# A change to a kernel

A Trainium2 kernel in Tile for eight cores. Each change is traced through the code before it is run; then its result is given, and at the end why.

## The inputs

From the reference program:

~~~python
kernel_name = 'mk_xattn_ffn_d2_seqx_r4_66ac8f'
~~~

The reference program's inputs, by name, type and shape, before any split over the cores:

~~~text
x: bfloat16 [2, 1024, 256]
ctx_1024: bfloat16 [2, 64, 256]
L0_xattn_W_q: bfloat16 [256, 256]
L0_xattn_W_k: bfloat16 [256, 256]
L0_xattn_W_v: bfloat16 [256, 256]
L0_xattn_W_fc: bfloat16 [256, 256]
L0_ffn_gate_w: bfloat16 [8, 256]
L0_ffn_experts_gate_up: bfloat16 [8, 704, 256]
L0_ffn_experts_down: bfloat16 [8, 256, 352]
L0_ffn_shared_gate_w: bfloat16 [704, 256]
L0_ffn_shared_up_w: bfloat16 [704, 256]
L0_ffn_shared_down_w: bfloat16 [256, 704]
L0_ffn_shared_expert_gate_w: bfloat16 [1, 256]
L1_xattn_Wq: bfloat16 [256, 256]
L1_xattn_bq: bfloat16 [256]
L1_xattn_Wk: bfloat16 [256, 256]
L1_xattn_bk: bfloat16 [256]
L1_xattn_Wv: bfloat16 [256, 256]
L1_xattn_bv: bfloat16 [256]
L1_xattn_Wo: bfloat16 [256, 256]
L1_xattn_bo: bfloat16 [256]
L1_ffn_Wr: bfloat16 [8, 256]
L1_ffn_A: bfloat16 [8, 64, 256]
L1_ffn_Bw: bfloat16 [8, 256, 64]
~~~

## The kernel

This version passes the check below.

~~~python
from concourse import mybir
import concourse.bass as bass
from concourse.masks import make_identity
from concourse.replica_groups import CoreAddress, get_dma_mask_from_physical, logical_to_physical_core_id
AF = mybir.ActivationFunctionType
OP = mybir.AluOpType
BF = mybir.dt.bfloat16
F32 = mybir.dt.float32
AX = mybir.AxisListType
ET = mybir.EngineType
D = 256
E = 8
NI = 704
LNEXP = "natural_log_exp_and_others"
def input_shard_spec():
    return {
        "x": ("core_a", ("core_b", "hbm"), None),
        "ctx_1024": ("core_a", None, None),
    }
def kernel(tc, ins, outs):
    nc = tc.nc
    with (
        tc.sbuf_pool(name="w", bufs=1) as W,
        tc.sbuf_pool(name="t", bufs=2) as T,
        tc.psum_pool(name="big", bufs=5) as PB,
        tc.psum_pool(name="sm", bufs=2) as PS,
        tc.psum_pool(name="acc", bufs=1) as PA,
        tc.manual_schedule(engines={ET.PE, ET.Activation, ET.DVE, ET.Pool, ET.SP}),
    ):
        Kern(tc, ins, outs, W, T, PB, PS, PA).run()
class Kern:
    def __init__(self, tc, ins, outs, W, T, PB, PS, PA):
        self.tc, self.nc, self.ins, self.out = tc, tc.nc, ins, outs[0]
        self.W, self.T, self.PB, self.PS, self.PA = W, T, PB, PS, PA
    def sm(self, shape, dt=F32):
        return self.PS.tile(shape, dt, name="sm", tag="sm")
    def big(self, shape, dt=F32):
        return self.PB.tile(shape, dt, name="big", tag="b")
    def loads(self):
        nc, W, ins = self.nc, self.W, self.ins
        act, sp, pool, dve = nc.scalar, nc.sync, nc.gpsimd, nc.vector
        self.x0 = [W.tile([128, D], BF, name=f"x0_{t}") for t in range(2)]
        for t in range(2):
            act.dma_start(out=self.x0[t][:], in_=ins["x"][0, 128 * t:128 * t + 128, :])
        act.preload_act_table_set(LNEXP)
        self.ctxT = W.tile([128, 2, 64], BF, name="ctxT")
        sp.dma_start_transpose(out=self.ctxT[:], in_=ins["ctx_1024"][0])
        def wT(name, key):
            t = W.tile([128, 2, 256], BF, name=name)
            sp.dma_start_transpose(out=t[:], in_=ins[key][:, :])
            return t
        self.wk0 = wT("wk0", "L0_xattn_W_k")
        self.wq0 = wT("wq0", "L0_xattn_W_q")
        self.wv0 = wT("wv0", "L0_xattn_W_v")
        self.wo0 = wT("wo0", "L0_xattn_W_fc")
        self.warm = W.tile([128, 512], BF, name="warm")
        dve.memset(self.warm[:], 0.0)
        self.eps = W.tile([128, 1], F32, name="eps")
        dve.memset(self.eps[:], 1e-5)
        self.ident = W.tile([128, 128], BF, name="ident")
        make_identity(nc, self.ident[:])
        self.identf = W.tile([128, 128], F32, name="identf")
        make_identity(nc, self.identf[:])
        bsel = W.tile([128, 8, 2], F32, name="bsel")
        dve.memset(bsel[:], 0.0)
        dve.memset(bsel[0:1, 0:4, 0:1], 1.0)
        dve.memset(bsel[0:1, 4:8, 1:2], 1.0)
        self.e0 = W.tile([128, 2, 128], F32, name="e0")
        dve.tensor_copy(self.e0[:].unsqueeze(1), bsel[:, bass.ds(self.pid, 1), :].unsqueeze(3).broadcast_to([128, 1, 2, 128]))
        hm = W.tile([128, 8], BF, name="hmask")
        pool.memset(hm[:], 0.25)
        pool.affine_select(out=hm[:], in_=hm[:], compare_op=OP.is_ge, fill=0.0, base=0, pattern=[[-16, 8]], channel_multiplier=1)
        pool.affine_select(out=hm[:], in_=hm[:], compare_op=OP.is_ge, fill=0.0, base=15, pattern=[[16, 8]], channel_multiplier=-1)
        self.hm = hm
        self.mask2 = W.tile([128, 2], F32, name="mask2")
        dve.reduce_sum(self.mask2[:], hm[:].rearrange("p (j a) -> p a j", a=2), AX.X)
        self.sel4 = W.tile([128, 4], BF, name="sel4")
        dve.reduce_max(self.sel4[:], hm[:].rearrange("p (j a) -> p j a", a=2), AX.X)
        self.ones4 = W.tile([4, 1], BF, name="ones4")
        dve.memset(self.ones4[:], 1.0)
        self.vbd = []
        for l in range(2):
            vbd = W.tile([128, 8, 34], BF, name=f"vbd{l}")
            pool.memset(vbd[:], 0.0)
            pool.memset(vbd[0:64, :, 32:33], 1.0)
            pool.memset(vbd[64:128, :, 33:34], 1.0)
            self.vbd.append(vbd)
        gw = W.tile([9, 256], BF, name="gw")
        pool.dma_start(out=gw[0:8, :], in_=ins["L0_ffn_gate_w"][:, :])
        pool.dma_start(out=gw[8:9, :], in_=ins["L0_ffn_shared_expert_gate_w"][:, :])
        self.gw = gw
        self.sele = W.tile([128, 9 * 128], BF, name="sele")
        pool.memset(self.sele[:], 1.0)
        pool.affine_select(out=self.sele[:], in_=self.sele[:], compare_op=OP.is_ge, fill=0.0, base=0, pattern=[[1, 9 * 128]], channel_multiplier=-128)
        pool.affine_select(out=self.sele[:], in_=self.sele[:], compare_op=OP.is_ge, fill=0.0, base=127, pattern=[[-1, 9 * 128]], channel_multiplier=128)
        self.wTt = W.tile([128, 256], BF, name="wTt")
        dve.memset(self.wTt[:], 0.0)
        self.guT = W.tile([128, 2, E * NI], BF, name="guT")
        self.sgT = W.tile([128, 2, NI], BF, name="sgT")
        self.suT = W.tile([128, 2, NI], BF, name="suT")
        self.edT = [W.tile([128, 2, 512], BF, name=f"edT{i}") for i in range(4)]
        self.edL = [W.tile([128, 1, 1024], BF, name=f"edL{i}") for i in range(2)]
        self.sdT = W.tile([128, 5, 256], BF, name="sdT")
        self.sdL = W.tile([128, 1, 256], BF, name="sdL")
        gu_flat = ins["L0_ffn_experts_gate_up"].rearrange("e i f -> (e i) f")
        ed_flat = ins["L0_ffn_experts_down"].rearrange("e h i -> (e h) i")
        def gu(e, n):
            sp.dma_start_transpose(out=self.guT[:, :, e * NI:(e + n) * NI], in_=gu_flat[e * NI:(e + n) * NI, :])
        def ed(i):
            sp.dma_start_transpose(out=self.edT[i][:], in_=ed_flat[i * 512:(i + 1) * 512, 0:256])
        def edl(i):
            sp.dma_start_transpose(out=self.edL[i][:], in_=ed_flat[i * 1024:(i + 1) * 1024, 224:352])
        gu(0, 1), gu(1, 1), gu(2, 2), ed(0), edl(0), gu(4, 2), ed(1), gu(6, 2), ed(2)
        sp.dma_start_transpose(out=self.sgT[:], in_=ins["L0_ffn_shared_gate_w"][:, :])
        sp.dma_start_transpose(out=self.suT[:], in_=ins["L0_ffn_shared_up_w"][:, :])
        edl(1), ed(3)
        sp.dma_start_transpose(out=self.sdT[:], in_=ins["L0_ffn_shared_down_w"][:, 0:640])
        sp.dma_start_transpose(out=self.sdL[:], in_=ins["L0_ffn_shared_down_w"][:, 576:704])
    def loads1(self):
        nc, W, ins = self.nc, self.W, self.ins
        pool = nc.gpsimd
        def ld(name, shape, src):
            t = W.tile(shape, BF, name=name)
            pool.dma_start(out=t[:], in_=src)
            return t
        def wN(name, key):
            return ld(name, [128, 2, 256], ins[key][:, :].rearrange("(c p) o -> p c o", p=128))
        self.wk1 = wN("wk1", "L1_xattn_Wk")
        self.wv1 = wN("wv1", "L1_xattn_Wv")
        self.wq1 = wN("wq1", "L1_xattn_Wq")
        self.wo1 = wN("wo1", "L1_xattn_Wo")
        self.bq = ld("bq", [128, 2], ins["L1_xattn_bq"][:].rearrange("(c p) -> p c", p=128))
        self.bv = ld("bv", [128, 256], ins["L1_xattn_bv"][:].partition_broadcast(128))
        self.bo = ld("bo", [128, 256], ins["L1_xattn_bo"][:].partition_broadcast(128))
        self.wr = ld("wr", [8, 256], ins["L1_ffn_Wr"][:, :])
        self.An = ld("An", [128, 4, 256], ins["L1_ffn_A"].rearrange("(c e) r f -> (e r) c f", e=2))
        self.Bn = W.tile([128, 2, E, 64], BF, name="Bn")
        for c in range(2):
            pool.dma_start(out=self.Bn[:, c], in_=ins["L1_ffn_Bw"].rearrange("e (c p) r -> c p e r", p=128)[c])
        self.every = [W.tile([128, 7, 256], BF, name=f"every{t}") for t in range(2)]
        self.y = [W.tile([128, D], BF, name=f"y{t}") for t in range(2)]
        for t in range(2):
            pool.memset(self.every[t][:], 0.0)
        self.cen = W.tile([128, 2, 256], BF, name="cen")
        pool.memset(self.cen[:], -1.0 / D)
        for c in range(2):
            pool.affine_select(out=self.cen[:, c], in_=self.cen[:, c], compare_op=OP.not_equal, fill=1.0 - 1.0 / D, base=128 * c, pattern=[[-1, 256]], channel_multiplier=1)
        for i in range(2):
            pool.memset(self.edL[i][0:32], 0.0)
    def warmup(self, n):
        p = self.PA.tile([128, 512], F32, name="wrm", tag="acc")
        for _ in range(n):
            self.nc.tensor.matmul(p[:], self.warm[:, 0:128], self.warm[:], start=True, stop=True)
    def ctx_prep(self):
        dve, W = self.nc.vector, self.W
        ctxT = self.ctxT
        cm = W.tile([128, 2], F32, name="cm")
        dve.reduce_sum(cm[:], ctxT[:], AX.X)
        self.ctxc = W.tile([128, 2, 64], BF, name="ctxc")
        dve.scalar_tensor_tensor(self.ctxc[:], cm[:].unsqueeze(2).broadcast_to([128, 2, 64]), -1.0 / 64, ctxT[:], OP.mult, OP.add)
        self.ctxT2 = W.tile([128, 2, 2, 64], BF, name="ctxT2")
        dve.tensor_copy(self.ctxT2[:], ctxT[:].unsqueeze(2).broadcast_to([128, 2, 2, 64]))
    def ctx_k(self, l, wk):
        pe, dve = self.nc.tensor, self.nc.vector
        kp = self.sm([128, 2, 64])
        for c in range(2):
            for f in range(2):
                pe.matmul(kp[:, c], wk[:, f, 128 * c:128 * c + 128], self.ctxc[:, f, :], start=f == 0, stop=f == 1)
        kb = self.W.tile([128, 2, 2, 64], BF, name=f"kb{l}")
        dve.tensor_tensor(
            kb[:],
            kp[:].unsqueeze(2).broadcast_to([128, 2, 2, 64]),
            self.mask2[:].unsqueeze(1).unsqueeze(3).broadcast_to([128, 2, 2, 64]),
            OP.mult,
        )
        return kb
    def ctx_v(self, l, wv, bv):
        pe, dve, act = self.nc.tensor, self.nc.vector, self.nc.scalar
        vbd = self.vbd[l]
        vp = self.sm([128, 256])
        for f in range(2):
            pe.matmul(vp[:], self.ctxT2[:, f].rearrange("p a k -> p (a k)"), wv[:, f, :], start=f == 0, stop=f == 1)
        vv = vp[:].rearrange("p (t d) -> p t d", d=32)
        for a in range(2):
            r, cs = slice(64 * a, 64 * a + 64), slice(16 * a, 16 * a + 16)
            if bv is None:
                dve.tensor_copy(vbd[r, :, cs], vv[r, :, cs])
            else:
                bb = bv[:].rearrange("p (t d) -> p t d", d=32)
                dve.tensor_tensor(vbd[r, :, cs], vv[r, :, cs], bb[r, :, cs], OP.add)
        return vbd
    def ln_dve(self, S, x, again=False):
        dve, T = self.nc.vector, self.T
        S["x"] = x
        st = T.tile([128, 6], F32, name="st")
        if not again:
            S["mv"] = T.tile([128, 2], F32, name="mv")
        dve.bn_stats(st[:], x)
        dve.bn_aggr(S["mv"][:], st[:])
    def ln_act(self, S, again=False):
        act, T = self.nc.scalar, self.T
        ls = T.tile([128, 1], F32, name="ls")
        if not again:
            S["rs"] = T.tile([128, 1], F32, name="rs", bufs=4)
        rs = S["rs"]
        act.activation(ls[:], S["mv"][:, 1:2], AF.Ln, bias=self.eps[:])
        act.activation(rs[:], ls[:], AF.Exp, scale=-0.5)
    def ln_apply(self, S, name):
        xl = S["xl"] = self.T.tile([128, D], BF, name=name)
        self.nc.vector.tensor_scalar(xl[:], S["x"], S["mv"][:, 0:1], S["rs"][:], OP.subtract, OP.mult)
    def transpose2(self, x, name, eng):
        p = self.sm([128, 2, 128], BF)
        for c in range(2):
            self.nc.tensor.transpose(p[:, c], x[:, 128 * c:128 * c + 128], self.ident[:])
        o = self.T.tile([128, 2, 128], BF, name=name)
        eng(o[:], p[:])
        return o
    def at_q(self, S, wq, bq, ps=None):
        pe = self.nc.tensor
        qp = (ps or self.sm)([128, 2, 128])
        for c in range(2):
            for f in range(2):
                pe.matmul(qp[:, c], wq[:, f, 128 * c:128 * c + 128], S["xT"][:, f], start=f == 0, stop=f == 1)
        q = S["q"] = self.T.tile([128, 2, 128], BF, name="q")
        if bq is None:
            self.nc.vector.tensor_copy(q[:], qp[:])
        else:
            self.nc.vector.tensor_tensor(q[:], qp[:], bq[:].unsqueeze(2).broadcast_to([128, 2, 128]), OP.add)
    def at_s(self, S, kb, lo=0, hi=4):
        pe, act = self.nc.tensor, self.nc.scalar
        if lo == 0:
            S["pT"] = self.T.tile([128, 4, 2, 128], BF, name="pT")
        pT = S["pT"]
        for j in range(lo, hi):
            r = slice(32 * j, 32 * j + 32)
            sT = self.big([128, 2, 128])
            for c in range(2):
                pe.matmul(sT[:, c], kb[r, c].rearrange("p a k -> p (a k)"), S["q"][r, c], start=True, stop=True)
            act.activation(pT[:, j], sT[:], AF.Exp)
    def bound_a(self, l, wq, bq):
        pe, dve, W = self.nc.tensor, self.nc.vector, self.W
        gp = self.gp = self.big([128, 2, 128])
        for c in range(2):
            for f in range(2):
                w = wq[:, f, 128 * c:128 * c + 128]
                pe.matmul(gp[:, c], w, w, start=f == 0, stop=f == 1)
        self.bsel = None
        if bq is not None:
            self.bsel = W.tile([128, 2, 4], BF, name=f"bsel{l}")
            dve.tensor_tensor(self.bsel[:], self.sel4[:].unsqueeze(1).broadcast_to([128, 2, 4]), bq[:].unsqueeze(2).broadcast_to([128, 2, 4]), OP.mult)
    def bound_a2(self, l):
        gm = self.gm = self.W.tile([128, 2, 128], BF, name=f"gm{l}")
        self.nc.vector.tensor_tensor(
            gm[:].rearrange("p c (h d) -> p c h d", d=16),
            self.gp[:].rearrange("p c (h d) -> p c h d", d=16),
            self.hm[:].unsqueeze(1).unsqueeze(3).broadcast_to([128, 2, 8, 16]),
            OP.mult,
        )
    def bound_b(self, l, kb):
        vp = self.vp = self.big([128, 2, 128])
        for c in range(2):
            self.nc.tensor.matmul(vp[:, c], self.gm[:, c], kb[:, c].rearrange("p a k -> p (a k)"), start=True, stop=True)
    def bound_b2(self, l, kb):
        self.pr = self.W.tile([128, 2, 128], BF, name=f"pr{l}")
        self.nc.vector.tensor_tensor(self.pr[:], self.vp[:], kb[:].rearrange("p c a k -> p c (a k)"), OP.mult)
    def bound_c(self, l, kb):
        pe = self.nc.tensor
        n = 1 if self.bsel is None else 2
        qd = self.qd = self.big([4, n, 256])
        pe.matmul(qd[:, 0], self.sel4[:], self.pr[:].rearrange("p c k -> p (c k)"), start=True, stop=True)
        if n == 2:
            for c in range(2):
                pe.matmul(qd[:, 1, 128 * c:128 * c + 128], self.bsel[:, c], kb[:, c].rearrange("p a k -> p (a k)"), start=True, stop=True)
    def bound_c2(self, l):
        dve, W, qd = self.nc.vector, self.W, self.qd
        mx = W.tile([4, 2], F32, name=f"mx{l}")
        dve.reduce_max(mx[:, 0:1], qd[:, 0], AX.X)
        if self.bsel is not None:
            b2 = W.tile([4, 256], F32, name=f"b2{l}")
            self.nc.scalar.activation(b2[:], qd[:, 1], AF.Square)
            dve.reduce_max(mx[:, 1:2], b2[:], AX.X)
            dve.scalar_tensor_tensor(mx[:, 0:1], mx[:, 1:2], 32.0 / 8352.0, mx[:, 0:1], OP.mult, OP.add)
        self.over = W.tile([4, 1], BF, name=f"over{l}")
        dve.tensor_scalar(self.over[:], mx[:, 0:1], 6400.0 / 8352.0, None, OP.is_gt)
    def bound_d(self, l):
        cnt = self.big([1, 1])
        self.nc.tensor.matmul(cnt[:], self.over[:], self.ones4[:], start=True, stop=True)
        self.fl = self.W.tile([1, 1], mybir.dt.int32, name=f"fl{l}")
        self.nc.vector.tensor_copy(self.fl[:], cnt[:])
    def load_flag(self):
        return self.nc.values_load(self.fl[0:1, 0:1], engines=[ET.PE, ET.Activation, ET.DVE], min_val=0, max_val=4)
    def at_safe(self, S, kb, vbd):
        pe, dve, act, T = self.nc.tensor, self.nc.vector, self.nc.scalar, self.T
        sps = [self.big([128, 2, 128]) for _ in range(2)]
        pp = self.big([128, 2, 128], BF)
        for j in range(4):
            r = slice(32 * j, 32 * j + 32)
            sp_ = sps[j % 2]
            for c in range(2):
                pe.matmul(sp_[:, c], S["q"][r, c], kb[r, c].rearrange("p a k -> p (a k)"), start=True, stop=True)
            heads = sp_[:].rearrange("p c (a k) -> p (c a) k", a=2)
            m = T.tile([128, 4], F32, name="msafe", bufs=1)
            dve.reduce_max(m[:], heads, AX.X)
            d = T.tile([128, 4, 64], F32, name="dsafe", bufs=1)
            dve.tensor_tensor(d[:], heads, m[:].unsqueeze(2).broadcast_to([128, 4, 64]), OP.subtract)
            P = T.tile([128, 2, 128], BF, name="Psafe", bufs=1)
            act.activation(P[:].rearrange("p c k -> p (c k)"), d[:].rearrange("p h k -> p (h k)"), AF.Exp)
            for c in range(2):
                pe.transpose(pp[:, c], P[:, c], self.ident[:])
            dve.tensor_copy(S["pT"][:, j], pp[:])
        o = S["o"]
        self.at_v(S, vbd, o)
    def at_v(self, S, vbd, o=None):
        self.at_v_mm(S, vbd)
        self.at_v_n(S, o)
    def at_v_mm(self, S, vbd):
        pe = self.nc.tensor
        np_ = S["np"] = self.sm([128, 8, 34])
        for j in range(4):
            for c in range(2):
                pe.matmul(np_[:, 4 * c + j], S["pT"][:, j, c], vbd[:, 4 * c + j], start=True, stop=True)
    def at_v_n(self, S, o=None):
        dve, np_ = self.nc.vector, S["np"]
        rc = self.T.tile([128, 8, 2], F32, name="rc")
        dve.reciprocal(rc[:], np_[:, :, 32:34])
        if o is None:
            o = S["o"] = self.T.tile([128, D], BF, name="o")
        dve.tensor_tensor(
            o[:].rearrange("p (t a d) -> p t a d", a=2, d=16),
            np_[:, :, 0:32].rearrange("p t (a d) -> p t a d", d=16),
            rc[:].unsqueeze(3).broadcast_to([128, 8, 2, 16]),
            OP.mult,
        )
    def at_o(self, S, wo, res, name, dt=F32, x=None):
        pe, dve = self.nc.tensor, self.nc.vector
        fp = self.sm([128, D])
        for c in range(2):
            pe.matmul(fp[:], S["oT"][:, c], wo[:, c], start=c == 0, stop=c == 1)
        if x is None:
            x = self.W.tile([128, D], dt, name=name)
        dve.tensor_tensor(x[:], fp[:], res, OP.add)
        return x
    def router_prep(self):
        act, W = self.nc.scalar, self.W
        gs = W.tile([9, 1], F32, name="gs")
        gcp = W.tile([9, 256], BF, name="gcp")
        act.activation(gcp[:], self.gw[:], AF.Copy, scale=-1.0 / D, accum_out=gs[:])
        self.gc = W.tile([9, 256], F32, name="gc")
        act.activation(self.gc[:], self.gw[:], AF.Identity, bias=gs[:])
    def router_prep2(self):
        pe, act, W, gc = self.nc.tensor, self.nc.scalar, self.W, self.gc
        gp = self.big([128, 2, 16])
        for c in range(2):
            pe.transpose(gp[:, c, 0:9], gc[:, 128 * c:128 * c + 128], self.identf[0:9, 0:9])
        self.gT = W.tile([128, 2, 9], F32, name="gT")
        act.copy(self.gT[:], gp[:, :, 0:9])
    def router_t(self, S):
        p = self.sm([128, 2, 128])
        for c in range(2):
            self.nc.tensor.transpose(p[:, c], S["x1"][:, 128 * c:128 * c + 128], self.identf[:])
        S["x1Tp"] = p
    def router_tc(self, S, again=False):
        if not again:
            S["x1T"] = self.T.tile([128, 2, 128], F32, name="x1T")
        self.nc.scalar.copy(S["x1T"][:], S["x1Tp"][:])
    def router_mm(self, S, t):
        for f in range(2):
            self.nc.tensor.matmul(self.lp[:, t, 0:9], S["x1T"][:, f], self.gT[:, f], start=f == 0, stop=f == 1)
    def router_w(self, A, B):
        dve, act, T = self.nc.vector, self.nc.scalar, self.T
        lg = self.lg = T.tile([128, 2, 9], F32, name="lg")
        for t, S in ((0, A), (1, B)):
            dve.tensor_scalar(lg[:, t], self.lp[:, t, 0:9], S["rs"][:], None, OP.mult)
        m8 = T.tile([128, 2, 8], F32, name="m8")
        for t in range(2):
            dve.max(m8[:, t], lg[:, t, 0:8])
        d = T.tile([128, 2, 9], F32, name="dl")
        dve.tensor_copy(d[:, :, 8:9], lg[:, :, 8:9])
        dve.tensor_tensor(d[:, :, 0:8], lg[:, :, 0:8], m8[:, :, 0:1].broadcast_to([128, 2, 8]), OP.subtract)
        th = self.th = T.tile([128, 2, 9], F32, name="th")
        act.activation(th[:], d[:], AF.Tanh, scale=0.5)
        self.msk = T.tile([128, 2, 8], F32, name="msk")
        dve.tensor_tensor(self.msk[:], lg[:, :, 0:8], m8[:, :, 1:2].broadcast_to([128, 2, 8]), OP.is_ge)
    def router_w2(self, step):
        dve, T = self.nc.vector, self.T
        if step == 1:
            dve.tensor_tensor(self.w9[:, :, 0:8], self.e2[:], self.rc[:].unsqueeze(2).broadcast_to([128, 2, 8]), OP.mult)
            return
        th = self.th
        w9 = self.w9 = T.tile([128, 2, 9], BF, name="w9")
        a = T.tile([128, 2, 8], F32, name="ra")
        dve.tensor_scalar(a[:], th[:, :, 0:8], -1.0, 1.0, OP.mult, OP.add)
        dve.tensor_scalar(w9[:, :, 8:9], th[:, :, 8:9], 0.5, 0.5, OP.mult, OP.add)
        r = T.tile([128, 2, 8], F32, name="rr")
        dve.reciprocal(r[:], a[:])
        ex = T.tile([128, 2, 8], F32, name="ex")
        dve.scalar_tensor_tensor(ex[:], th[:, :, 0:8], 1.0, r[:], OP.add, OP.mult)
        sm = T.tile([128, 2], F32, name="smx")
        dve.reduce_sum(sm[:], ex[:], AX.X)
        e2 = T.tile([128, 2, 8], F32, name="e2")
        dve.tensor_tensor(e2[:], ex[:], self.msk[:], OP.mult)
        rc = T.tile([128, 2], F32, name="rcx")
        dve.reciprocal(rc[:], sm[:])
        self.e2, self.rc = e2, rc
    def router_b(self, k):
        pe, act = self.nc.tensor, self.nc.scalar
        if k == 0:
            wp = self.sm([9, 2, 128], BF)
            for t in range(2):
                pe.transpose(wp[:, t], self.w9[:, t], self.ident[:])
            act.copy(self.wTt[0:9], wp[:].rearrange("p t n -> p (t n)"))
            self.wB = self.W.tile([128, 9, 2, 128], BF, name="wB")
        n = 1 if k == 4 else 2
        bp = self.sm([128, 2, 256])
        for j in range(n):
            e = 2 * k + j
            pe.matmul(bp[:, j], self.sele[:, 128 * e:128 * e + 128], self.wTt[:], start=True, stop=True)
        act.copy(self.wB[:, 2 * k:2 * k + n].rearrange("p e t n -> p e (t n)"), bp[:, 0:n])
    def gu(self, S, g):
        self.gu_mm(S, g)
        self.gu_h(S, g)
    def gu_mm(self, S, g):
        pe, dve, act, T = self.nc.tensor, self.nc.vector, self.nc.scalar, self.T
        offs, soffs = [0, 128, 224], [0, 128, 256, 384, 512, 576]
        gps, ups = self.big([128, 3, 128]), self.big([128, 3, 128])
        for dst, up in ((gps, 0), (ups, 1)):
            for j in range(3):
                for f in range(2):
                    if g < 8:
                        o = g * NI + up * 352 + offs[j]
                        lw = self.guT[:, f, o:o + 128]
                    else:
                        o = soffs[3 * (g - 8) + j]
                        lw = (self.suT if up else self.sgT)[:, f, o:o + 128]
                    pe.matmul(dst[:, j], lw, S["x2T"][:, f], start=f == 0, stop=f == 1)
        sg = T.tile([128, 3, 128], BF, name="sg", bufs=4)
        act.activation(sg[:], gps[:], AF.Silu)
        S["gu", g] = sg, ups
    def gu_h(self, S, g):
        sg, ups = S.pop(("gu", g))
        hu = self.T.tile([128, 3, 128], BF, name="hu", bufs=8)
        dve = self.nc.vector
        dve.tensor_tensor(hu[:], sg[:], ups[:], OP.mult)
        S["hu", g] = hu
    def hw(self, S, g, eng):
        e = min(g, 8)
        hu = S.pop(("hu", g))
        eng.tensor_tensor(S["hT"][:, 3 * g:3 * g + 3], hu[:], self.wB[:, e:e + 1, S["t"]].broadcast_to([128, 3, 128]), OP.mult)
    def down(self, S, lo, hi):
        for i in range(lo, hi):
            g, j = divmod(i, 3)
            lh = S["hT"][:, i]
            if g < 8:
                c = slice(256 * (g % 2), 256 * (g % 2) + 256)
                rhs = self.edT[g // 2][:, j, c] if j < 2 else self.edL[g // 4][:, 0, 256 * (g % 4):256 * (g % 4) + 256]
            elif i < 29:
                rhs = self.sdT[:, i - 24]
            else:
                rhs, lh = self.sdL[64:128, 0], S["hT"][64:128, i]
            self.nc.tensor.matmul(S["acc"][:], lh, rhs, start=i == 0, stop=i == 29)
    def l1_prep(self, step):
        pe, dve, act, pool, W = self.nc.tensor, self.nc.vector, self.nc.scalar, self.nc.gpsimd, self.W
        if step == 0:
            self.kb1 = self.ctx_k(1, self.wk1)
            self.ctx_v(1, self.wv1, self.bv)
        elif step in (1, 2):
            if step == 1:
                self.BT = W.tile([128, 4, 256], BF, name="BT")
            bp = self.big([128, 2, 256], BF)
            for c in range(2):
                for j in range(2):
                    e = 4 * (step - 1) + 2 * j
                    pe.transpose(bp[:, j, 128 * c:128 * c + 128], self.Bn[:, c, e:e + 2].rearrange("p e r -> p (e r)"), self.ident[:])
            act.copy(self.BT[:, 2 * step - 2:2 * step], bp[:])
        elif step == 30:
            self.sA = W.tile([128, 4], F32, name="sA")
            self.scr = W.tile([128, 256], BF, name="scr")
            for j in range(2):
                act.activation(self.scr[:], self.An[:, j], AF.Copy, accum_out=self.sA[:, j:j + 1])
        elif step == 31:
            sA, scr = self.sA, self.scr
            for j in range(2, 4):
                act.activation(scr[:], self.An[:, j], AF.Copy, accum_out=sA[:, j:j + 1])
            self.Ac = W.tile([128, 4, 256], BF, name="Ac")
            nA = W.tile([128, 4], F32, name="nA")
            pool.tensor_scalar(nA[:], sA[:], -1.0 / D, None, OP.mult)
            pool.tensor_tensor(self.Ac[:], self.An[:], nA[:].unsqueeze(2).broadcast_to([128, 4, 256]), OP.add)
            sw = W.tile([8, 1], F32, name="sw")
            act.activation(scr[0:8], self.wr[:], AF.Copy, accum_out=sw[:])
            nw = W.tile([8, 1], F32, name="nw")
            pool.tensor_scalar(nw[:], sw[:], -1.0 / D, None, OP.mult)
            self.wrc = W.tile([8, 256], F32, name="wrc")
            pool.tensor_tensor(self.wrc[:], self.wr[:], nw[:].broadcast_to([8, 256]), OP.add)
        elif step == 4:
            rp = self.sm([128, 2, 8])
            for c in range(2):
                pe.transpose(rp[:, c], self.wrc[:, 128 * c:128 * c + 128], self.identf[0:8, 0:8])
            self.wrT = W.tile([128, 2, 8], BF, name="wrT")
            act.copy(self.wrT[:], rp[:])
    def run(self):
        nc, tc, W, T = self.nc, self.tc, self.W, self.T
        pe, dve, act, pool, sp = nc.tensor, nc.vector, nc.scalar, nc.gpsimd, nc.sync
        self.pid = dve.partition_id()
        A, B = {"t": 0}, {"t": 1}
        TT = ((0, A), (1, B))
        self.loads()
        self.warmup(6)
        for t, S in TT:
            self.ln_dve(S, self.x0[t][:])
            self.ln_act(S)
        self.ctx_prep()
        for t, S in TT:
            self.ln_apply(S, "xl")
        A["xT"] = self.transpose2(A["xl"], "xT", act.copy)
        kb0 = self.ctx_k(0, self.wk0)
        B["xT"] = self.transpose2(B["xl"], "xT", act.copy)
        self.bound_a(0, self.wq0, None)
        self.at_q(A, self.wq0, None)
        self.bound_a2(0)
        self.at_q(B, self.wq0, None)
        self.router_prep()
        self.at_s(A, kb0)
        self.ctx_v(0, self.wv0, None)
        self.bound_b(0, kb0)
        self.bound_b2(0, kb0)
        self.at_s(B, kb0)
        self.at_v(A, self.vbd[0])
        self.at_v_mm(B, self.vbd[0])
        self.bound_c(0, kb0)
        self.at_v_n(B)
        self.bound_c2(0)
        A["oT"] = self.transpose2(A["o"], "oT", act.copy)
        self.router_prep2()
        A["x1"] = self.at_o(A, self.wo0, self.x0[0][:], "x1_0")
        B["oT"] = self.transpose2(B["o"], "oT", act.copy)
        self.bound_d(0)
        B["x1"] = self.at_o(B, self.wo0, self.x0[1][:], "x1_1")
        flag0 = self.load_flag()
        with tc.If(flag0 != 0):
            for t, S in TT:
                self.at_safe(S, kb0, self.vbd[0])
                S["oT"] = self.transpose2(S["o"], "oT", act.copy)
                self.at_o(S, self.wo0, self.x0[t][:], None, x=S["x1"])
        for t, S in TT:
            self.router_t(S)
            self.ln_dve(S, S["x1"][:])
        self.lp = self.sm([128, 2, 16])
        for t, S in TT:
            self.router_tc(S)
            self.ln_act(S)
        act.preload_act_table_set("silu_and_others")
        for t, S in TT:
            self.ln_apply(S, "xl")
        for t, S in TT:
            self.router_mm(S, t)
            S["x2T"] = self.transpose2(S["xl"], f"x2T{t}", dve.tensor_copy)
            S["hT"] = W.tile([128, 30, 128], BF, name=f"hT{t}")
        self.router_w(A, B)
        self.gu_mm(A, 0)
        self.gu_mm(B, 0)
        self.router_w2(0)
        self.gu_h(A, 0)
        self.router_w2(1)
        self.gu_h(B, 0)
        self.gu(A, 1)
        self.router_b(0)
        self.gu(B, 1)
        self.router_b(1)
        self.gu(A, 2)
        self.hw(A, 0, dve)
        self.router_b(2)
        self.hw(B, 0, dve)
        self.gu(B, 2)
        self.hw(A, 1, dve)
        self.router_b(3)
        self.gu(A, 3)
        self.hw(B, 1, dve)
        self.hw(A, 2, dve)
        self.router_b(4)
        self.gu(B, 3)
        self.loads1()
        A["acc"] = self.PA.tile([128, D], F32, name="accA", tag="acc")
        self.hw(B, 2, dve)
        for g in range(4, 9):
            self.down(A, 3 * (g - 4), 3 * (g - 3))
            self.gu(A, g)
            self.hw(A, g - 1, dve)
            if g == 8:
                self.down(A, 15, 18)
                self.gu(A, 9)
                self.hw(A, 8, dve)
                self.down(A, 18, 21)
            self.gu(B, g)
            self.hw(B, g - 1, pool if g < 8 else dve)
            if g == 8:
                self.hw(A, 9, dve)
            if g == 4:
                self.l1_prep(0)
                self.l1_prep(30)
            elif g == 5:
                self.bound_a(1, self.wq1, self.bq)
                self.bound_a2(1)
                self.l1_prep(31)
            elif g == 6:
                self.bound_b(1, self.kb1)
                self.bound_b2(1, self.kb1)
            elif g == 7:
                self.bound_c(1, self.kb1)
                self.bound_c2(1)
            else:
                self.bound_d(1)
                self.l1_prep(4)
        self.down(A, 21, 27)
        self.gu(B, 9)
        act.preload_act_table_set(LNEXP)
        self.hw(B, 8, dve)
        self.down(A, 27, 30)
        B["acc"] = self.big([128, D])
        def x2(S):
            x = S["x2"] = T.tile([128, D], F32, name="x2")
            dve.tensor_tensor(x[:], S["acc"][:], S["x1"][:], OP.add)
            xb = S["x2b"] = T.tile([128, D], F32, name="x2b")
            pool.tensor_tensor(xb[:], x[:], self.bo[:], OP.add)
        def weights_T(c):
            p = self.big([128, 4, 128], BF)
            for j in range(4):
                pe.transpose(p[:, j], self.Ac[:, j, 128 * c:128 * c + 128], self.ident[:])
            act.copy(self.AcT[:, c], p[:])
        self.AcT = W.tile([128, 2, 4, 128], BF, name="AcT")
        x2(A)
        self.ln_dve(A, A["x2"][:])
        self.ln_act(A)
        flag1 = self.load_flag()
        self.hw(B, 9, dve)
        self.ln_apply(A, "xl")
        self.down(B, 0, 20)
        A["xT"] = self.transpose2(A["xl"], "xT", act.copy)
        self.down(B, 20, 24)
        self.at_q(A, self.wq1, self.bq)
        self.down(B, 24, 28)
        self.at_s(A, self.kb1)
        self.down(B, 28, 30)
        x2(B)
        self.warmup(1)
        self.ln_dve(B, B["x2"][:])
        self.at_v(A, self.vbd[1])
        self.ln_act(B)
        weights_T(0)
        self.warmup(2)
        with tc.If(flag1 != 0):
            self.at_safe(A, self.kb1, self.vbd[1])
        self.ln_apply(B, "xl")
        A["oT"] = self.transpose2(A["o"], "oT", dve.tensor_copy)
        B["xT"] = self.transpose2(B["xl"], "xT", act.copy)
        A["x3"] = self.at_o(A, self.wo1, A["x2b"][:], "x3_0", BF)
        weights_T(1)
        self.warmup(1)
        self.ln_dve(A, A["x3"][:])
        A["x3T"] = self.transpose2(A["x3"], "x3T0", act.copy)
        self.ln_act(A)
        self.warmup(2)
        lp = self.sm([128, 8])
        for f in range(2):
            pe.matmul(lp[:], A["x3T"][:, f], self.wrT[:, f], start=f == 0, stop=f == 1)
        m8 = T.tile([128, 8], F32, name="m81")
        dve.max(m8[:], lp[:])
        dl = T.tile([128, 8], F32, name="dl1")
        dve.tensor_scalar(dl[:], lp[:], m8[:, 0:1], None, OP.subtract)
        mk = T.tile([128, 8], F32, name="mk1")
        dve.tensor_scalar(mk[:], lp[:], m8[:, 1:2], None, OP.is_ge)
        ex = T.tile([128, 8], F32, name="ex1")
        act.activation(ex[:], dl[:], AF.Exp, scale=A["rs"][:])
        self.l1_prep(1)
        self.at_q(B, self.wq1, self.bq, self.big)
        self.at_s(B, self.kb1)
        G = W.tile([128, 9], F32, name="G")
        Gall = W.tile([128, 8, 9], F32, name="Gall")
        dve.scalar_tensor_tensor(G[:, 0:8], ex[:], 1.0, mk[:], OP.mult, OP.mult, accum_out=G[:, 8:9])
        with tc.collective(replica_groups=[list(range(8))], shared_outs=[Gall[:]], sems=1) as cc:
            (recv,) = cc.sems
            cc.remote_dma_broadcast_einops(Gall[:], G[:], remote_sem=recv, repeat="R p f -> S p R f")
            cc.wait_inc(recv, 16, acquire=[Gall[:]])
        def mid_mm(S):
            p = S["midp"] = self.big([128, 4, 128])
            for j in range(4):
                for f in range(2):
                    pe.matmul(p[:, j], self.AcT[:, f, j], S["x3T"][:, f], start=f == 0, stop=f == 1)
            mid = S["mid"] = W.tile([128, 4, 128], BF, name=f"mid{S['t']}")
            act.copy(mid[:], p[:])
        mid_mm(A)
        self.l1_prep(2)
        self.at_v(B, self.vbd[1])
        self.warmup(3)
        gcol = self.big([128, 9])
        for i in range(2):
            pe.matmul(gcol[:], self.e0[:, i], Gall[:, 4 * i], start=i == 0, stop=i == 1)
        with tc.If(flag1 != 0):
            self.at_safe(B, self.kb1, self.vbd[1])
        B["oT"] = self.transpose2(B["o"], "oT", act.copy)
        self.warmup(1)
        B["x3"] = self.W.tile([128, D], BF, name="x3_1")
        gcs = W.tile([128, 4], F32, name="gcs")
        rg = T.tile([128, 1], F32, name="rg")
        dve.reciprocal(rg[:], gcol[:, 8:9])
        for a in range(2):
            r = slice(64 * a, 64 * a + 64)
            dve.tensor_scalar(gcs[r], gcol[r, a:8:2], rg[r], None, OP.mult)
        gB = W.tile([128, 4, 256], BF, name="gB")
        for j in range(4):
            if j < 3:
                dve.tensor_scalar(gB[:, j], self.BT[:, j], gcs[:, j:j + 1], None, OP.mult)
            else:
                act.mul(gB[:, j], self.BT[:, j], gcs[:, j:j + 1])
        self.at_o(B, self.wo1, B["x2b"][:], None, x=B["x3"])
        every, y = self.every, self.y
        yp = [self.big([128, D]) for t in range(2)]
        def y_mm(S, rhs, first):
            for f in range(2):
                pe.matmul(yp[S["t"]][:], S["x3T"][:, f], rhs[:, f], start=first and f == 0, stop=not first and f == 1)
        def y_out(S):
            dve.scalar_tensor_tensor(y[S["t"]][:], yp[S["t"]][:], S["rs"][:], S["x3"][:], OP.mult, OP.add)
        y_mm(A, self.cen, True)
        self.warmup(1)
        for j in range(4):
            pe.matmul(yp[0][:], A["mid"][:, j], gB[:, j], start=False, stop=j == 3)
        y_out(A)
        weff = W.tile([128, 2, 256], BF, name="weff")
        wp_ = [self.big([128, 256]) for c in range(2)]
        for c in range(2):
            for j in range(4):
                pe.matmul(wp_[c][:], self.Ac[:, j, 128 * c:128 * c + 128], gB[:, j], start=j == 0, stop=j == 3)
            if c == 0:
                B["x3T"] = self.transpose2(B["x3"], "x3T1", act.copy)
        self.ln_dve(B, B["x3"][:])
        act.copy(weff[:, 0], wp_[0][:])
        self.ln_act(B)
        dve.tensor_copy(weff[:, 1], wp_[1][:])
        y_mm(B, self.cen, True)
        y_mm(B, weff, False)
        y_out(B)
        of = self.out[:, :, :].rearrange("b n d -> (b n) d").rearrange("(r t p) d -> p r t d", t=2, p=128)
        with tc.collective(replica_groups=[list(range(8))], shared_outs=[e[:] for e in every], sems=2) as cc:
            for arm in tc.SwitchCoreId([ET.Pool]):
                rank = arm.logical % 8
                base = arm.logical - rank
                node = arm.node_id_4
                phys = [logical_to_physical_core_id(base + r, node) for r in range(8)]
                mask = [get_dma_mask_from_physical(phys[r], phys[0]) for r in range(8)]
                home = CoreAddress.from_physical(phys[0])
                if rank:
                    for t in range(2):
                        cc.remote_dma(
                            every[t][:, rank - 1],
                            y[t][:],
                            remote_sem=cc.sems[t],
                            pid=home.pnc,
                            routing_id=home.rid,
                            dma_engine_mask=mask[rank],
                        )
                else:
                    cc.wait_entry_barrier(synchronizes=[e[:] for e in every])
                    for t in range(2):
                        cc.wait_inc(cc.sems[t], sum(m.bit_count() for m in mask[1:]), acquire=[every[t][:]])
        for t in range(2):
            sp.dma_start(out=of[:, 0, t], in_=y[t][:])
            sp.dma_start(out=of[:, 1:, t], in_=every[t][:])
~~~

## The check

Each version is built for the chip and then run in the instruction-level simulator with its race detector on. The run must end, and the outputs must be finite and agree with the reference within bounds. A version can fail by a data race, a semaphore race, a deadlock, NaN or inf, wrong values, a read of memory that it has not written, or a refusal by the build. The simulator fills memory that was never written with NaN and refuses most reads of bytes that still belong to an earlier tile. Tile gives a tile its slot at its first write; tiles of one tag take their slots in the order in which the code first writes them, while other ready work may be reordered; a deadlock over slots is found when the kernel is built. The race detector takes semaphore waits and drains, with what follows from them, as order. Queue order serves between TensorE's matmuls and transposes, except in the row-tile case below; on another engine it does not order a compute instruction's write after an earlier compute instruction's read, whatever the distance. It also counts as data races, when nothing orders them, two engines on one PSUM bank and 32-partition quadrant, reads included; two matmuls from different row tiles of one tiling mode into one bank and quadrant; and two Pool instructions in which different Q7 cores both read or both write the same 16 partitions, the cores being counted from each operand's start partition. A wait on an engine's compute instruction covers its earlier compute instructions. Most reads of SBUF or PSUM bytes last written under another tensor's name are refused, padding included.

## Change 1, to the kernel above

~~~diff
--- before.py
+++ after.py
@@ -99,7 +99,8 @@
         self.sgT = W.tile([128, 2, NI], BF, name="sgT")
         self.suT = W.tile([128, 2, NI], BF, name="suT")
         self.edT = [W.tile([128, 2, 512], BF, name=f"edT{i}") for i in range(4)]
-        self.edL = [W.tile([128, 1, 1024], BF, name=f"edL{i}") for i in range(2)]
+        self.edL = W.tile([128, 8, 256], BF, name="edL")
+        self.edR = W.tile([128, 6, 256], BF, name="edR")
         self.sdT = W.tile([128, 5, 256], BF, name="sdT")
         self.sdL = W.tile([128, 1, 256], BF, name="sdL")
         gu_flat = ins["L0_ffn_experts_gate_up"].rearrange("e i f -> (e i) f")
@@ -109,12 +110,17 @@
         def ed(i):
             sp.dma_start_transpose(out=self.edT[i][:], in_=ed_flat[i * 512:(i + 1) * 512, 0:256])
         def edl(i):
-            sp.dma_start_transpose(out=self.edL[i][:], in_=ed_flat[i * 1024:(i + 1) * 1024, 224:352])
-        gu(0, 1), gu(1, 1), gu(2, 2), ed(0), edl(0), gu(4, 2), ed(1), gu(6, 2), ed(2)
+            out = self.edL[:, 4 * i:4 * i + 4].rearrange("p e h -> p (e h)").unsqueeze(1)
+            sp.dma_start_transpose(out=out, in_=ed_flat[i * 1024:(i + 1) * 1024, 224:352])
+        gu(0, 1), gu(1, 1), gu(2, 2), gu(4, 2), ed(0), gu(6, 2), ed(1), ed(2)
         sp.dma_start_transpose(out=self.sgT[:], in_=ins["L0_ffn_shared_gate_w"][:, :])
         sp.dma_start_transpose(out=self.suT[:], in_=ins["L0_ffn_shared_up_w"][:, :])
-        edl(1), ed(3)
+        ed(3), edl(0), edl(1)
         sp.dma_start_transpose(out=self.sdT[:], in_=ins["L0_ffn_shared_down_w"][:, 0:640])
+        for a in range(2):
+            sp.dma_start(out=self.edR[64 * a:64 * a + 64, 0:4], in_=self.edL[32:96, a:8:2])
+        for b in range(4):
+            sp.dma_start(out=self.edR[32 * b:32 * b + 32, 4:6], in_=self.edL[96:128, b:8:4])
         sp.dma_start_transpose(out=self.sdL[:], in_=ins["L0_ffn_shared_down_w"][:, 576:704])
     def loads1(self):
         nc, W, ins = self.nc, self.W, self.ins
@@ -145,8 +151,6 @@
         pool.memset(self.cen[:], -1.0 / D)
         for c in range(2):
             pool.affine_select(out=self.cen[:, c], in_=self.cen[:, c], compare_op=OP.not_equal, fill=1.0 - 1.0 / D, base=128 * c, pattern=[[-1, 256]], channel_multiplier=1)
-        for i in range(2):
-            pool.memset(self.edL[i][0:32], 0.0)
     def warmup(self, n):
         p = self.PA.tile([128, 512], F32, name="wrm", tag="acc")
         for _ in range(n):
@@ -419,45 +423,72 @@
     def gu(self, S, g):
         self.gu_mm(S, g)
         self.gu_h(S, g)
-    def gu_mm(self, S, g):
-        pe, dve, act, T = self.nc.tensor, self.nc.vector, self.nc.scalar, self.T
-        offs, soffs = [0, 128, 224], [0, 128, 256, 384, 512, 576]
-        gps, ups = self.big([128, 3, 128]), self.big([128, 3, 128])
+    def gu_w(self, u, j, f, up):
+        if u < 4:
+            o = (2 * u + j // 2) * NI + up * 352 + 128 * (j % 2)
+            return self.guT[:, f, o:o + 128]
+        ex = self.guT[:, f].rearrange("p (e i) -> p e i", i=NI)
+        if u == 4:
+            return ex[:, 2 * j:2 * j + 2, 256 + 352 * up:320 + 352 * up]
+        if u == 5 and j < 2:
+            return ex[:, 4 * j:4 * j + 4, 320 + 352 * up:352 + 352 * up]
+        o = [0, 128, 256, 384, 512, 576][j - 2 if u == 5 else j + 2]
+        return (self.suT if up else self.sgT)[:, f, o:o + 128]
+    def gu_mm(self, S, u):
+        pe, act, T = self.nc.tensor, self.nc.scalar, self.T
+        gps, ups = self.big([128, 4, 128]), self.big([128, 4, 128])
         for dst, up in ((gps, 0), (ups, 1)):
-            for j in range(3):
+            for j in range(4):
                 for f in range(2):
-                    if g < 8:
-                        o = g * NI + up * 352 + offs[j]
-                        lw = self.guT[:, f, o:o + 128]
-                    else:
-                        o = soffs[3 * (g - 8) + j]
-                        lw = (self.suT if up else self.sgT)[:, f, o:o + 128]
-                    pe.matmul(dst[:, j], lw, S["x2T"][:, f], start=f == 0, stop=f == 1)
-        sg = T.tile([128, 3, 128], BF, name="sg", bufs=4)
+                    pe.matmul(dst[:, j], self.gu_w(u, j, f, up), S["x2T"][:, f], start=f == 0, stop=f == 1)
+        sg = T.tile([128, 4, 128], BF, name="sg", bufs=4)
         act.activation(sg[:], gps[:], AF.Silu)
-        S["gu", g] = sg, ups
-    def gu_h(self, S, g):
-        sg, ups = S.pop(("gu", g))
-        hu = self.T.tile([128, 3, 128], BF, name="hu", bufs=8)
-        dve = self.nc.vector
-        dve.tensor_tensor(hu[:], sg[:], ups[:], OP.mult)
-        S["hu", g] = hu
-    def hw(self, S, g, eng):
-        e = min(g, 8)
-        hu = S.pop(("hu", g))
-        eng.tensor_tensor(S["hT"][:, 3 * g:3 * g + 3], hu[:], self.wB[:, e:e + 1, S["t"]].broadcast_to([128, 3, 128]), OP.mult)
+        S["gu", u] = sg, ups
+    def gu_h(self, S, u):
+        sg, ups = S.pop(("gu", u))
+        hu = self.T.tile([128, 4, 128], BF, name="hu", bufs=8)
+        self.nc.vector.tensor_tensor(hu[:], sg[:], ups[:], OP.mult)
+        S["hu", u] = hu
+    def hw(self, S, u, eng):
+        t, hT = S["t"], S["hT"]
+        hu = S.pop(("hu", u))
+        if u < 4:
+            eng.tensor_tensor(
+                hT[:, 4 * u:4 * u + 4].rearrange("p (e j) n -> p e j n", j=2),
+                hu[:].rearrange("p (e j) n -> p e j n", j=2),
+                self.wB[:, 2 * u:2 * u + 2, t].unsqueeze(2).broadcast_to([128, 2, 2, 128]),
+                OP.mult,
+            )
+        elif u == 4:
+            eng.tensor_tensor(hT[:, 16:20], hu[:], self.wX[:, 0:4, t], OP.mult)
+        else:
+            lo = 0
+            if u == 5:
+                eng.tensor_tensor(hT[:, 20:22], hu[:, 0:2], self.wX[:, 4:6, t], OP.mult)
+                lo = 2
+            eng.tensor_tensor(hT[:, 4 * u + lo:4 * u + 4], hu[:, lo:4], self.wB[:, 8:9, t].broadcast_to([128, 4 - lo, 128]), OP.mult)
+    def mixed_gates(self):
+        pool = self.nc.gpsimd
+        self.wX = self.W.tile([128, 6, 2, 128], BF, name="wX")
+        for a in range(2):
+            r = slice(64 * a, 64 * a + 64)
+            pool.dma_start(out=self.wX[r, 0:4], in_=self.wB[r, a:8:2])
+        for b in range(4):
+            r = slice(32 * b, 32 * b + 32)
+            pool.dma_start(out=self.wX[r, 4:6], in_=self.wB[r, b:8:4])
     def down(self, S, lo, hi):
         for i in range(lo, hi):
-            g, j = divmod(i, 3)
             lh = S["hT"][:, i]
-            if g < 8:
-                c = slice(256 * (g % 2), 256 * (g % 2) + 256)
-                rhs = self.edT[g // 2][:, j, c] if j < 2 else self.edL[g // 4][:, 0, 256 * (g % 4):256 * (g % 4) + 256]
-            elif i < 29:
-                rhs = self.sdT[:, i - 24]
+            if i < 16:
+                e, j = divmod(i, 2)
+                rhs = self.edT[e // 2][:, j, 256 * (e % 2):256 * (e % 2) + 256]
+            elif i < 22:
+                rhs = self.edR[:, i - 16]
+            elif i < 27:
+                rhs = self.sdT[:, i - 22]
             else:
                 rhs, lh = self.sdL[64:128, 0], S["hT"][64:128, i]
-            self.nc.tensor.matmul(S["acc"][:], lh, rhs, start=i == 0, stop=i == 29)
+            self.nc.tensor.matmul(S["acc"][:], lh, rhs, start=i == 0, stop=i == 27)
     def l1_prep(self, step):
         pe, dve, act, pool, W = self.nc.tensor, self.nc.vector, self.nc.scalar, self.nc.gpsimd, self.W
         if step == 0:
@@ -554,7 +585,7 @@
         for t, S in TT:
             self.router_mm(S, t)
             S["x2T"] = self.transpose2(S["xl"], f"x2T{t}", dve.tensor_copy)
-            S["hT"] = W.tile([128, 30, 128], BF, name=f"hT{t}")
+            S["hT"] = W.tile([128, 28, 128], BF, name=f"hT{t}")
         self.router_w(A, B)
         self.gu_mm(A, 0)
         self.gu_mm(B, 0)
@@ -564,57 +595,56 @@
         self.gu_h(B, 0)
         self.gu(A, 1)
         self.router_b(0)
+        self.hw(A, 0, dve)
         self.gu(B, 1)
         self.router_b(1)
-        self.gu(A, 2)
-        self.hw(A, 0, dve)
-        self.router_b(2)
         self.hw(B, 0, dve)
-        self.gu(B, 2)
-        self.hw(A, 1, dve)
-        self.router_b(3)
-        self.gu(A, 3)
-        self.hw(B, 1, dve)
-        self.hw(A, 2, dve)
-        self.router_b(4)
-        self.gu(B, 3)
         self.loads1()
         A["acc"] = self.PA.tile([128, D], F32, name="accA", tag="acc")
-        self.hw(B, 2, dve)
-        for g in range(4, 9):
-            self.down(A, 3 * (g - 4), 3 * (g - 3))
-            self.gu(A, g)
-            self.hw(A, g - 1, dve)
-            if g == 8:
-                self.down(A, 15, 18)
-                self.gu(A, 9)
-                self.hw(A, 8, dve)
-                self.down(A, 18, 21)
-            self.gu(B, g)
-            self.hw(B, g - 1, pool if g < 8 else dve)
-            if g == 8:
-                self.hw(A, 9, dve)
-            if g == 4:
-                self.l1_prep(0)
-                self.l1_prep(30)
-            elif g == 5:
-                self.bound_a(1, self.wq1, self.bq)
-                self.bound_a2(1)
-                self.l1_prep(31)
-            elif g == 6:
-                self.bound_b(1, self.kb1)
-                self.bound_b2(1, self.kb1)
-            elif g == 7:
-                self.bound_c(1, self.kb1)
-                self.bound_c2(1)
-            else:
-                self.bound_d(1)
-                self.l1_prep(4)
-        self.down(A, 21, 27)
-        self.gu(B, 9)
+        self.gu(A, 2)
+        self.router_b(2)
+        self.hw(A, 1, dve)
+        self.gu(B, 2)
+        self.router_b(3)
+        self.mixed_gates()
+        self.hw(B, 1, dve)
+        self.router_b(4)
+        self.down(A, 0, 4)
+        self.gu(A, 3)
+        self.hw(A, 2, dve)
+        self.down(A, 4, 8)
+        self.gu(B, 3)
+        self.hw(B, 2, pool)
+        self.l1_prep(0)
+        self.l1_prep(30)
+        self.down(A, 8, 12)
+        self.gu(A, 4)
+        self.hw(A, 3, dve)
+        self.gu(B, 4)
+        self.hw(B, 3, pool)
+        self.bound_a(1, self.wq1, self.bq)
+        self.bound_a2(1)
+        self.l1_prep(31)
+        self.down(A, 12, 16)
+        self.gu(A, 5)
+        self.hw(A, 4, dve)
+        self.gu(B, 5)
+        self.hw(B, 4, pool)
+        self.bound_b(1, self.kb1)
+        self.bound_b2(1, self.kb1)
+        self.gu(A, 6)
+        self.hw(A, 5, dve)
+        self.down(A, 16, 20)
+        self.bound_c(1, self.kb1)
+        self.bound_c2(1)
+        self.hw(A, 6, dve)
+        self.down(A, 20, 22)
+        self.gu(B, 6)
         act.preload_act_table_set(LNEXP)
-        self.hw(B, 8, dve)
-        self.down(A, 27, 30)
+        self.hw(B, 5, dve)
+        self.bound_d(1)
+        self.l1_prep(4)
+        self.down(A, 22, 28)
         B["acc"] = self.big([128, D])
         def x2(S):
             x = S["x2"] = T.tile([128, D], F32, name="x2")
@@ -631,15 +661,15 @@
         self.ln_dve(A, A["x2"][:])
         self.ln_act(A)
         flag1 = self.load_flag()
-        self.hw(B, 9, dve)
+        self.hw(B, 6, dve)
         self.ln_apply(A, "xl")
-        self.down(B, 0, 20)
+        self.down(B, 0, 18)
         A["xT"] = self.transpose2(A["xl"], "xT", act.copy)
-        self.down(B, 20, 24)
+        self.down(B, 18, 22)
         self.at_q(A, self.wq1, self.bq)
-        self.down(B, 24, 28)
+        self.down(B, 22, 26)
         self.at_s(A, self.kb1)
-        self.down(B, 28, 30)
+        self.down(B, 26, 28)
         x2(B)
         self.warmup(1)
         self.ln_dve(B, B["x2"][:])
~~~

### Trace

1. Inventory, in diff order.
 - `edL`: two [128,1,1024] tiles become one [128,8,256]. New `edR` is [128,6,256].
 - SP queue: `edl(i)` writes slices of the new `edL`, the loads are reordered, and six plain SBUF-to-SBUF DMAs fill `edR` before the `sdL` transpose.
 - `loads1`: the Pool memset of `edL[i][0:32]` goes.
 - `gu_w`, `gu_mm`, `gu_h`: units of 4 chunks replace groups of 3. PSUM tiles are [128,4,128], tag `b`. `sg` and `hu` grow.
 - `hw`: gates from `wB` or the new `wX`. `mixed_gates` fills `wX` by six Pool DMAs.
 - `down`: 28 chunks instead of 30. `hT` shrinks.
 - `run`: new interleaving of `gu`, `hw`, `down`, `bound_*` and `l1_prep`.

2. `edL` contents. `ed_flat[i*1024:(i+1)*1024, 224:352]` has 1024 rows (4 experts × 256) and 128 columns. The destination `self.edL[:, 4*i:4*i+4]`, merged and unsqueezed, is [128,1,1024], the old tile's shape. Partition p holds column 224+p, so 32:96 are columns 256–319 and 96:128 are columns 320–351.

3. `edR` coverage. For a=0,1, `edR[64a:64a+64, 0:4]` takes `edL[32:96, a:8:2]`: 64×4×256 on both sides, slot k from expert 2k+a. For b=0..3, `edR[32b:32b+32, 4:6]` takes `edL[96:128, b:8:4]`: 32×2×256, slot 4+k from expert 4k+b; b=3 gives experts 3 and 7. Slots 0–5 are written on all 128 partitions.
 Is the read after the transposes ordered? Sharing a queue is not enough: the Trainium skill's DMA page states that a DMA reading what an earlier one wrote must wait for the completion semaphore. Both accesses name tile `edL`, so Tile's read-after-write edge places that wait. Plain copies beside transposes need no serialization by the same page, and every transpose here is issued from SP. Partition is dim 0 on both sides, with the expert step inside the row.

4. Removed memset. It zeroed columns 224–255, which the old third chunk (offset 224) overlapped. The new chunks are 0–127, 128–255, a 64-wide piece at 256 and a 32-wide piece at 320: 352 in total, no overlap. `down` no longer reads `edL`, and the copies read only partitions 32–127. The zeroing has no remaining reader.

5. Weights by unit. u=0, j=3: expert 1, offset 704+128, column 128 of gate. u=3, j=2: expert 7, offset 4928. u=4, j=3: experts 6 and 7, columns 256:320 for gate and 608:672 for up, so partitions 0–63 are expert 6 and 64–127 expert 7. u=5, j=1: experts 4–7, 320:352 and 672:704; 704 ends exactly at NI. Shared: u=5, j=2,3 give offsets 0 and 128; u=6 gives 256, 384, 512, 576.
 These match `edR`: slot 3 has experts 6 and 7 in halves, slot 5 has experts 4..7 in quarters.

6. Is the stationary operand legal? `ex[:, 2*j:2*j+2, ...]` is [128,2,64] with expert step 704, and u=5 gives [128,4,32]. Both have 128 columns for an output of 128 partitions. An operand is a start address plus step/count pairs, so the form is expressible, and 704 fits 16 bits. Earlier non-contiguous stationary slices of this kind are absent (`kb` was merged to two dims), so the builder's handling of a three-dim `lhsT` is not shown by a printed line. This remains the open risk; no printed rule refuses it.

7. `down`. i=0..15: e,j=divmod(i,2); hT index 4u+j gives expert 2u+j//2 and chunk j%2, so i=7 is expert 3 chunk 1, equal to `edT[1][:,1,256:512]`. i=16..21: `edR[:, i-16]`. i=22..26: `sdT[:,0..4]`, columns 0–639. i=27: hT[27] starts at 576, and rows 64:128 are 640–703, matching `sdL[64:128]`. Start at 0, stop at 27; A's last call is 22..28 and B's 26..28.

8. Gates. `wX[64a.., 0:4]` from `wB[r, a:8:2]` gives expert 2k+a; `wX[32b.., 4:6]` gives 4k+b. Both match step 5. `mixed_gates` follows `router_b(3)`, so experts 0–7 are written. `router_b(4)` writes only index 8 afterwards. `hw(A,0)` reads wB 0:2 after `router_b(0)`, `hw(A,1)` reads 2:4 after `router_b(1)`, `hw(A,2)` reads 4:6 after `router_b(2)`, and u=5,6 read index 8 after `router_b(4)`. `hw(A,4)` and Pool's `hw(B,4)` need the DMA data; tile `wX` carries that dependency.
 The four-dim multiply has three free dims, as `ctx_k`'s `kb` multiply has. Pool's operands are all SBUF and start at partition 0, so each Q7 core stays on its own partitions.

9. Writes before reads on `hT`. A: `hw` 0 before down 0–4, 1 before 4–8, 2 before 8–12, 3 before 12–16, 4 and 5 before 16–20, 6 before 22–28. B: 0..6 all precede `down(B,0,18)`. Each unit's gu comes once and before its hw.

10. PSUM. [128,4,128] F32 is 2048 bytes, exactly one bank; 5+2+1 banks are unchanged. Can five `b` slots deadlock? `gu_mm(A,0)` and `gu_mm(B,0)` take 4; `gu(A,1)` takes the fifth and the slot freed by A's first Silu. Its readers depend on no later PE work. `bound_a`, `bound_b`, `bound_c` and `bound_d` each have their readers issued right after, before another five tiles. `B["acc"]` follows the last `gu`. No cycle shows.
 The `acc` tag is `warmup`, then `A["acc"]`, then `warmup` after `x2(A)`, as the code writes it.

11. Pool order: `loads1`, `mixed_gates`, hw(B,2), hw(B,3), `l1_prep(31)`, hw(B,4). `mixed_gates` waits for ACT's copies, which depend on PE and DVE work not needing later Pool work. `l1_prep(0)` needs only loads issued earlier. No circular wait.

12. ACT tables: Square in `bound_c2` precedes the last Silu. The LNEXP preload follows `gu(B,6)`, and only copies lie between it and `ln_act`.

13. Space: edR +3072, wX +3072, hT −1024, hu +2048, sg +1024, total +8192 bytes. The W tiles sum to about 124 KB, and the T tiles add roughly 36 KB, far below 208 KiB.

14. Weighing. Values, coverage and order agree. The riskiest new data access is the `edR` copy from freshly transposed `edL`, closed by Tile's dependency on that tile. A build refusal over the three-dim stationary operand is the main remaining doubt. The forecast is a pass.

Verdict before the run: it passes the check (chance of passing: 75 in 100).

### Result

The version was refused by the build.

~~~text
AssertionError: matmul: the stationary operand (lhsT) lowers to [[11264, 128], [704, 2], [1, 64]], which must be a [K, M] pattern with exactly one free dimension (got 3 dims including the partition dim); slice or rearrange lhsT so its free dims merge (the compiler back end: "RHS AP can only have one free dimension")
~~~

## Why change 1 failed

Another version passed the same check. Against the failing version (the hunks that bear on the fault; 3 others are left out):

~~~diff
--- before.py
+++ after.py
@@ -96,6 +96,8 @@
         self.wTt = W.tile([128, 256], BF, name="wTt")
         dve.memset(self.wTt[:], 0.0)
         self.guT = W.tile([128, 2, E * NI], BF, name="guT")
+        self.guP = W.tile([128, 2, 2, 4, 128], BF, name="guP")
+        self.guQ = W.tile([128, 2, 2, 2, 128], BF, name="guQ")
         self.sgT = W.tile([128, 2, NI], BF, name="sgT")
         self.suT = W.tile([128, 2, NI], BF, name="suT")
         self.edT = [W.tile([128, 2, 512], BF, name=f"edT{i}") for i in range(4)]
@@ -427,13 +435,17 @@
         if u < 4:
             o = (2 * u + j // 2) * NI + up * 352 + 128 * (j % 2)
             return self.guT[:, f, o:o + 128]
-        ex = self.guT[:, f].rearrange("p (e i) -> p e i", i=NI)
         if u == 4:
-            return ex[:, 2 * j:2 * j + 2, 256 + 352 * up:320 + 352 * up]
+            return self.guP[:, f, up, j]
         if u == 5 and j < 2:
-            return ex[:, 4 * j:4 * j + 4, 320 + 352 * up:352 + 352 * up]
+            return self.guQ[:, f, up, j]
         o = [0, 128, 256, 384, 512, 576][j - 2 if u == 5 else j + 2]
         return (self.suT if up else self.sgT)[:, f, o:o + 128]
+    def gu_rest(self, n, k, eng):
+        w = 128 // n
+        out = (self.guP if n == 2 else self.guQ)[:, :, :, k].rearrange("p f u (e i) -> p f u e i", i=w)
+        src = self.guT[:].rearrange("p f (e u i) -> p f u e i", e=E, u=2)[:, :, :, n * k:n * k + n, 256 if n == 2 else 320:320 if n == 2 else 352]
+        eng.tensor_copy(out, src)
     def gu_mm(self, S, u):
         pe, act, T = self.nc.tensor, self.nc.scalar, self.T
         gps, ups = self.big([128, 4, 128]), self.big([128, 4, 128])
@@ -600,6 +612,12 @@
         self.router_b(1)
         self.hw(B, 0, dve)
         self.loads1()
+        self.gu_rest(2, 0, pool)
+        self.gu_rest(2, 1, pool)
+        self.gu_rest(4, 0, pool)
+        self.gu_rest(2, 2, pool)
+        self.gu_rest(2, 3, pool)
+        self.gu_rest(4, 1, pool)
         A["acc"] = self.PA.tile([128, D], F32, name="accA", tag="acc")
         self.gu(A, 2)
         self.router_b(2)
~~~

The message prints the stationary operand as `[[11264, 128], [704, 2], [1, 64]]`. That is `gu_w` at u == 4: `ex[:, 2 * j:2 * j + 2, 256 + 352 * up:320 + 352 * up]`, a view of `self.guT[:, f]`. The partition step is 2 × 8 × 704 = 11264. Two experts lie 704 apart and each gives a run of 64, so 704 ≠ 64 and the two free dims cannot merge. `gu_mm` hands this straight to `pe.matmul` as `lhsT`. The message states the deciding rule: the operand must be a [K, M] pattern with exactly one free dimension. The u == 5 slices, `[704, 4], [1, 32]`, break the same rule and would be next; the build stopped before them.

The repair cures it. `gu_rest` copies the split columns on Pool into `guP` and `guQ`, and `gu_w` returns `self.guP[:, f, up, j]` or `self.guQ[:, f, up, j]`, each 128 contiguous elements. In the passing kernel every expert slice was a single range, `self.guT[:, f, o:o + 128]`; the third chunk overlapped the second at offset 224 rather than joining experts.

On a chip. The build refuses this version, so no program exists and nothing reaches a chip.

The trace in hindsight. The forecast was wrong. Step 6 looked at the right operand, worked out [128,2,64] with step 704, and saw that no earlier stationary slice had this form. It then argued "An operand is a start address plus step/count pairs, so the form is expressible" and went on because "no printed rule refuses it". That took the general operand encoding as proof for one instruction's operand. The printed code pointed the other way: `kb[r, c].rearrange("p a k -> p (a k)")` and `self.ctxT2[:, f].rearrange("p a k -> p (a k)")` merge to one free dim before use as `lhsT`, and `ctxT2` is a materialised broadcast copy of `ctxT` for just such a use.

Step 14 named the `edR` copy the riskiest data access and called this operand the main remaining doubt for the build, yet still forecast a pass at 75 in 100.

To carry over. When a change packs pieces of several blocks into one matmul, reduce each stationary slice to its step/count pairs: if the free dims do not merge into one, the build refuses it; slice or rearrange it so that they merge, or, as the repair here does, first copy the pieces together.
